# A change to a kernel

A Trainium2 kernel in Tile for eight cores. Each change is traced through the code before it is run; then its result is given, and at the end why.

## The inputs

From the reference program:

~~~python
kernel_name = 'mk_decoder_preln_d1_seqx_r4_aa304b'
~~~

The reference program's inputs, by name, type and shape, before any split over the cores:

~~~text
x: bfloat16 [16, 256, 512]
ctx_2048: bfloat16 [16, 256, 512]
L0_attn_qkv_w: bfloat16 [3072, 512]
L0_attn_qkv_b: bfloat16 [3072]
L0_attn_out_w: bfloat16 [512, 2048]
L0_attn_out_b: bfloat16 [512]
L0_attn_sinks: bfloat16 [32]
L0_xattn_ssm_kernel: bfloat16 [32, 512]
L0_xattn_D: bfloat16 [32]
L0_ffn_factors: bfloat16 [8, 512, 512]
L0_ffn_bias: bfloat16 [512]
~~~

## The kernel

This version passes the check below. Lines that stand in the diff are not repeated here, as marked.

~~~python
import contextlib
import math
import ml_dtypes
import numpy as np
import concourse.bass as bass
import concourse.tile as tile
from concourse import mybir
BF = mybir.dt.bfloat16
F32 = mybir.dt.float32
ALU = mybir.AluOpType
ACTF = mybir.ActivationFunctionType
AX = mybir.AxisListType
EPS = 1e-5
HI, LO = 1e26, 1e-26
def input_shard_spec():
# ... lines 16 to 24 stand in the diff
def _rope_tables():
    HD, T = 64, 256
    freq = 150000.0 ** (np.arange(0, HD, 2, dtype=np.float32) / HD)
    conc = 0.1 * math.log(32.0) + 1.0
    d_half = HD // 2
    low = d_half * math.log(256 / (32.0 * 2 * math.pi)) / math.log(150000.0)
    high = d_half * math.log(256 / (1.0 * 2 * math.pi)) / math.log(150000.0)
    interp = 1.0 / (32.0 * freq)
    extrap = 1.0 / freq
    ramp = np.clip((np.arange(d_half, dtype=np.float32) - low) / (high - low), 0.0, 1.0)
    mask = 1.0 - ramp
    inv = interp * (1.0 - mask) + extrap * mask
    fr = np.outer(np.arange(T, dtype=np.float32), inv)
    cos = (np.cos(fr) * conc).astype(np.float32).T
    sin = (np.sin(fr) * conc).astype(np.float32).T
    cos = np.tile(cos, (4, 1))
    sin = np.tile(sin, (4, 1))
    return cos, sin
def _consts():
    ident = np.eye(128, dtype=np.float32)
    perm = np.zeros((128, 128), np.float32)
    for r in range(8):
# ... lines 47 to 60 stand in the diff
        R[32 + f, f] = 1.0
    R2 = np.kron(np.eye(2, dtype=np.float32), R)
# ... lines 63 to 69 stand in the diff
    outs = [v[tuple(slice(None) for _ in v.shape)] for v in outs]
    x, ctx = ins["x"], ins["ctx_2048"]
    qkv_w, qkv_b = ins["L0_attn_qkv_w"], ins["L0_attn_qkv_b"]
    out_w, out_b = ins["L0_attn_out_w"], ins["L0_attn_out_b"]
    sinks, ssm, Dv = ins["L0_attn_sinks"], ins["L0_xattn_ssm_kernel"], ins["L0_xattn_D"]
    fac, fbias = ins["L0_ffn_factors"], ins["L0_ffn_bias"]
    out = outs[0]
    G8 = [list(range(8))]
    cst_np = _consts().astype(ml_dtypes.bfloat16)
    cst_dram = nc.inline_tensor(cst_np, name="cst")
    with contextlib.ExitStack() as es:
        P1 = es.enter_context(tc.tile_pool(name="p1", bufs=1))
        PS = es.enter_context(tc.tile_pool(name="ps_s", bufs=2, space=bass.MemoryType.PSUM))
        PA = es.enter_context(tc.tile_pool(name="ps_a", bufs=4, space=bass.MemoryType.PSUM))
        W2 = es.enter_context(tc.tile_pool(name="w2", bufs=2))
        W4 = es.enter_context(tc.tile_pool(name="w4", bufs=4))
        W8 = es.enter_context(tc.tile_pool(name="w8", bufs=8))
        W1 = es.enter_context(tc.tile_pool(name="w1", bufs=1))
        DR = es.enter_context(tc.tile_pool(name="dr", bufs=1, space=bass.MemoryType.DRAM))
        K1 = tc.tile_pool(name="k1", bufs=1)
        K1c = K1.__enter__()
        def psum(shape, dt=F32, tag="ps"):
            return PA.tile(shape, dt, name="ps", tag=tag)
        def rev(a, n, w):
# ... lines 94 to 128 stand in the diff
        rr = cst[:, 384:512]
        cos = cst[:, 512:768][:, None, :].broadcast_to([128, 2, 256])
# ... lines 131 to 137 stand in the diff
                out=b2d[0:16, s * 64 : s * 64 + 64],
                in_=bass.AP(
                    tensor=qkv_b.tensor, offset=qkv_b.offset + s * 256, ap=[[512, 4], [64, 4], [1, 64]]
                ),
            )
        nc.sync.dma_start(
# ... lines 144 to 151 stand in the diff
            )
            return t_
        vb = bcast_row("vb", qkv_b, 2560, 512)
        snk = bcast_row("snk", sinks, 0, 32)
        WC = [P1.tile([128, 8, 4, 128], BF, name=f"WC{i}", tag=f"big{i}") for i in range(3)]
        OWT = P1.tile([128, 8, 2, 512], BF, name="OWT")
        FA = P1.tile([128, 8, 4, 64], BF, name="FA")
        wt_my = [K1c.tile([128, 4, 128], BF, name=f"wt_my{i}") for i in range(3)]
        owt_my = K1c.tile([128, 2, 512], BF, name="owt_my")
        f_my = K1c.tile([128, 4, 64], BF, name="f_my")
        ps = psum([128, 4, 128], BF)
        for k in range(4):
            nc.tensor.transpose(ps[:, k, :], w_sb[:, 2, k * 128 : k * 128 + 128], ident)
        nc.scalar.copy(out=wt_my[2][:], in_=ps[:])
        for s in range(2):
            ps = psum([128, 4, 128], BF)
            for k in range(4):
                nc.tensor.transpose(ps[:, k, :], w_sb[:, s, k * 128 : k * 128 + 128], ident)
# ... lines 170 to 179 stand in the diff
        with tc.collective(
            replica_groups=G8, shared_outs=[w[:] for w in WC], sems=3
# ... lines 182 to 193 stand in the diff
                    nc.tensor.transpose(ps[:, t, :], ow_sb[:, t, j * 128 : j * 128 + 128], ident)
                nc.scalar.copy(out=owt_my[:, j, :], in_=ps[:].rearrange("p a b -> p (a b)"))
            psf = psum([128, 256])
            for r in range(8):
                nc.tensor.matmul(
                    psf[:], lhsT=ident, rhs=f_sb[:, r].rearrange("p a b -> p (a b)"),
                    start=(r == 0), stop=(r == 7),
                )
            nc.scalar.mul(out=f_my[:].rearrange("p a b -> p (a b)"), in_=psf[:], mul=1.0 / math.sqrt(8.0))
            with tc.collective(replica_groups=G8, shared_outs=[OWT[:], FA[:]], sems=2) as cc:
                for i, (dst, src) in enumerate(((OWT, owt_my), (FA, f_my))):
                    cc.wait_inc(cc.sems[i], send(cc, i, dst, src), acquire=[dst[:]])
        mhalf = P1.tile([128, 2], F32, name="mhalf")
        nc.vector.memset(mhalf[:], -0.5)
        def ln_stats(srcs):
            n = len(srcs)
            mv = W4.tile([128, 2, 2], F32, name="mv", tag="mv")
            for i, src in enumerate(srcs):
                st = W4.tile([128, 6], F32, name="st", tag="st")
                nc.vector.bn_stats(out=st[:], in_=src)
                nc.vector.bn_aggr(out=mv[:, i, :], in_=st[:])
            rs = W4.tile([128, 2], F32, name="rs", tag="rs")
            nc.gpsimd.tensor_scalar(
                out=rs[:, 0:n], in0=mv[:, 0:n, 1], scalar1=EPS, scalar2=None, op0=ALU.add)
            nc.gpsimd.tensor_tensor(out=rs[:, 0:n], in0=rs[:, 0:n], in1=mhalf[:, 0:n], op=ALU.pow)
            return mv, rs
        def ln_apply(dst, src, mv, rs, i):
            nc.vector.tensor_scalar(
                out=dst, in0=src, scalar1=mv[:, i, 0:1], scalar2=rs[:, i : i + 1],
                op0=ALU.subtract, op1=ALU.mult)
        xnT = P1.tile([128, 4, 512], BF, name="xnT")
        def ln1(b):
            mv, rs = ln_stats([x_sb[:, 2 * b, :], x_sb[:, 2 * b + 1, :]])
            for i in range(2):
                t = 2 * b + i
                xn = W2.tile([128, 512], BF, name="xn", tag="xn")
                ln_apply(xn[:], x_sb[:, t, :], mv, rs, i)
                ps = psum([128, 4, 128], BF)
                for k in range(4):
                    nc.tensor.transpose(ps[:, k, :], xn[:, k * 128 : k * 128 + 128], ident)
                nc.vector.tensor_copy(out=xnT[:, :, t * 128 : t * 128 + 128], in_=ps[:])
        Y = P1.tile([128, 4, 4, 5, 128], BF, name="Y")
        def conv_in(tt):
            ps = psum([128, 4, 128], BF)
            for t in range(4):
                nc.tensor.transpose(ps[:, t, :], ctx_sb[:, tt, t * 128 : t * 128 + 128], perm)
            cT = W2.tile([128, 4, 192], BF, name="cT", tag="cT")
            nc.scalar.copy(out=cT[:, :, 0:128], in_=ps[:])
            nc.vector.tensor_copy(out=cT[:, :, 128:192], in_=ps[:, :, 0:64])
            kv = W2.tile([128, 4, 5, 128], BF, name="kv", tag="kv")
            c = cT[:]
            for d in range(5):
                nc.vector.tensor_tensor(
                    out=kv[:, :, d, :], in0=c[:, :, 0:128], in1=c[:, :, d * 16 : d * 16 + 128], op=ALU.mult)
            return kv
        def conv(tt, kv):
            z = tt % 2
            for u in range(4):
                for h2 in range(2):
                    py = psum([128, 320])
                    for t in range(u + 1):
                        dl = u - t
                        nc.tensor.matmul(
                            py[:].rearrange("p (c r) -> p c r", r=8),
                            lhsT=T[:, 2 * z + h2, 384 - dl * 128 : 512 - dl * 128],
                            rhs=kv[:, t].rearrange("p d (i h r) -> p h (d i) r", h=2, r=8)[:, h2],
                            start=(t == 0), stop=(t == u))
                    nc.scalar.copy(
                        out=Y[:, tt, u].rearrange("p d (i h r) -> p h (d i) r", h=2, r=8)[:, h2],
                        in_=py[:].rearrange("p (c r) -> p c r", r=8))
        bcol = P1.tile([128, 20], F32, name="bcol")
        esk = P1.tile([128, 32], F32, name="esk")
        def biases():
            psb = psum([128, 20], BF)
            nc.tensor.transpose(psb[:], b2d[:], ident[0:20, 0:20])
            nc.vector.tensor_copy(out=bcol[:], in_=psb[:])
            nc.scalar.activation(out=esk[:], in_=snk[:], func=ACTF.Exp)
        V = P1.tile([128, 4, 8, 65], BF, name="V")
        nc.vector.memset(V[:, :, :, 64:65], 1.0)
        KR = P1.tile([128, 4, 512], BF, name="KR")
        RK = P1.tile([128, 4, 512], BF, name="RK")
        def vproj(t):
            ps = psum([128, 512])
            for k in range(4):
                nc.tensor.matmul(
                    ps[:].rearrange("p (g c) -> p g c", g=4), lhsT=xnT[:, k, t * 128 : t * 128 + 128],
                    rhs=WC[2][:].rearrange("p (g e) k c -> p g e k c", e=2)[:, :, 1, k, :],
                    start=(k == 0), stop=(k == 3))
            nc.vector.tensor_tensor(
                out=V[:, t, :, 0:64], in0=ps[:].rearrange("p (g d) -> p g d", g=8),
                in1=vb[:].rearrange("p (g d) -> p g d", g=8), op=ALU.add)
        def proj2(b, tiles):
            ps = psum([128, 2, 256])
            for i, (wc, slot, _) in enumerate(tiles):
                for k in range(4):
                    nc.tensor.matmul(ps[:, i, :], lhsT=WC[wc][:, slot, k, :],
                                     rhs=xnT[:, k, b * 256 : b * 256 + 256],
                                     start=(k == 0), stop=(k == 3))
            raw = W4.tile([128, 2, 256], BF, name="raw", tag="raw")
            for i, (_, _, bi) in enumerate(tiles):
                nc.scalar.activation(
                    out=raw[:, i, :], in_=ps[:, i, :], func=ACTF.Identity, bias=bcol[:, bi : bi + 1])
            c = W8.tile([128, 2, 256], BF, name="c", tag="c")
            s = W8.tile([128, 2, 256], BF, name="s", tag="s")
            nc.vector.tensor_tensor(out=c[:], in0=raw[:], in1=cos, op=ALU.mult)
            nc.vector.tensor_tensor(out=s[:], in0=raw[:], in1=sin, op=ALU.mult)
            return c, s
        def kproj(b):
            kk = [proj2(b, [(2, 2 * g, 16 + g) for g in (2 * h, 2 * h + 1)]) for h in range(2)]
            yield
            for h in range(2):
                kc, ks = kk[h]
                for dst, w_, r_, a_ in ((KR, rT, ks, kc), (RK, rr, kc, ks)):
                    p1 = psum([128, 2, 256])
                    nc.tensor.matmul(p1[:].rearrange("p a b -> p (a b)"), lhsT=w_,
                                     rhs=r_[:].rearrange("p a b -> p (a b)"), start=True, stop=True)
                    nc.vector.tensor_tensor(
# ... lines 311 to 397 stand in the diff
            mv, rs = ln_stats([xin])
            ln_apply(rev(xn[:], 4, 128), xin.rearrange("p (u l) -> p u l", u=4), mv, rs, 0)
            ps = psum([128, 4, 128], BF)
            for u in range(4):
                nc.tensor.transpose(ps[:, u, :], xn[:, u * 128 : u * 128 + 128], perm)
            qT = W2.tile([128, 4, 192], BF, name="qT", tag="qT")
            nc.scalar.copy(out=qT[:, :, 0:128], in_=ps[:])
            nc.scalar.copy(out=qT[:, :, 128:192], in_=ps[:, :, 0:64])
            pr = L1.tile([128, 8, 4, 128], BF, name="pr", tag="pr")
            px = psum([128, 512])
            nc.tensor.matmul(px[:], lhsT=perm, rhs=xin, start=True, stop=False)
            for e in range(5):
                nc.vector.tensor_tensor(
                    out=pr[:, e], in0=Y[:, t, :, e, :], in1=qT[:, :, e * 16 : e * 16 + 128], op=ALU.mult)
            for d in range(1, 4):
                e, n = 8 - d, 16 * d
                nc.vector.tensor_tensor(
                    out=pr[:, e, :, n:128], in0=Y[:, t, :, d, 0 : 128 - n], in1=qT[:, :, 0 : 128 - n],
                    op=ALU.mult)
                nc.vector.tensor_tensor(
                    out=pr[:, e, :, 0:n], in0=Y[:, t, :, d, 128 - n : 128], in1=qT[:, :, 128 - n : 128],
                    op=ALU.mult)
            for e in range(8):
                for u in range(4):
                    nc.tensor.matmul(
                        px[:, u * 128 : u * 128 + 128], lhsT=pr[:, e, u, :], rhs=anti,
                        start=False, stop=(u == 3 and e == 7))
            xn = W2.tile([128, 512], BF, name="xn", tag="xn")
            mv, rs = ln_stats([px[:]])
            ln_apply(xn[:], px[:], mv, rs, 0)
            x3 = W2.tile([128, 512], BF, name="x3", tag="x3")
            nc.scalar.copy(out=x3[:], in_=px[:])
            return xn, x3
        def p2b(t, xn, x3):
            ps = psum([128, 4, 128], BF)
            for k in range(4):
                nc.tensor.transpose(ps[:, k, :], xn[:, k * 128 : k * 128 + 128], permT)
            xT = W2.tile([128, 4, 128], BF, name="xT", tag="xT")
            nc.scalar.copy(out=xT[:], in_=ps[:])
            pf = psum([128, 512])
            nc.tensor.matmul(pf[:], lhsT=permT, rhs=x3[:], start=True, stop=False)
            for k in range(4):
                nc.tensor.matmul(pf[:].rearrange("p (r e) -> p r e", r=8), lhsT=xT[:, k, :],
# ... lines 441 to 447 stand in the diff
                cc.wait_inc(cc.sems[0], inc, acquire=[gat[:]])
            for sl in range(8):
                eng = nc.sync if (sl % 2 or t < 2) else nc.scalar
# ... lines 451 to 461 stand in the diff
            bad = W1.tile([128, 1], BF, name="bad", tag="bad")
            nc.vector.scalar_tensor_tensor(
# ... lines 464 to 473 stand in the diff
            for m in range(4):
                ps = psum([128, 256])
                for k in range(4):
                    nc.tensor.matmul(
                        ps[:], lhsT=dyn(WC[m % 2][:], 2, m // 2)[:, 0, k, :],
                        rhs=xnT[:, k, b * 256 : b * 256 + 256], start=(k == 0), stop=(k == 3))
                raw = W1.tile([128, 256], BF, name="fraw", tag="fraw")
                nc.vector.tensor_tensor(
                    out=raw[:], in0=ps[:], in1=dyn(bcol[:], 4, m).broadcast_to([128, 256]), op=ALU.add)
                q = W4.tile([128, 2, 256], BF, name="fq", tag="fq")
                nc.vector.tensor_tensor(out=q[:, 0], in0=raw[:], in1=cos[:, 0], op=ALU.mult)
                nc.vector.tensor_tensor(out=q[:, 1], in0=raw[:], in1=sin[:, 0], op=ALU.mult)
                Q.append(q)
            krg = W1.tile([128, 256], BF, name="krg", tag="krg")
            rkg = W1.tile([128, 256], BF, name="rkg", tag="rkg")
            nc.vector.tensor_copy(out=krg[:], in_=dyn(KR[:], 1)[:, 0, b * 256 : b * 256 + 256])
# ... lines 490 to 503 stand in the diff
                        nc.tensor.matmul(sp[:, 0:nk], lhsT=Q[m][pr, 0, qq], rhs=krg[pr, 0:nk],
                                         start=True, stop=False)
                        nc.tensor.matmul(sp[:, 0:nk], lhsT=Q[m][pr, 1, qq], rhs=rkg[pr, 0:nk],
                                         start=False, stop=True)
                        lg = W1.tile([128, 256], F32, name="lg", tag="lg")
                        nc.scalar.activation(out=lg[:, 0:nk], in_=sp[:, 0:nk], func=ACTF.Copy, scale=0.125)
                        nc.gpsimd.affine_select(
                            out=lg[:, nk - 128 : nk], in_=lg[:, nk - 128 : nk], pattern=[[-1, 128]],
                            compare_op=ALU.is_ge, fill=-3e38, base=0, channel_multiplier=1)
                        if hq:
                            nc.gpsimd.affine_select(
                                out=lg[:, 0:128], in_=lg[:, 0:128], pattern=[[1, 128]],
                                compare_op=ALU.is_gt, fill=-3e38, base=0, channel_multiplier=-1)
                        nm = W1.tile([128, 1], F32, name="nm", tag="nm")
                        nc.vector.tensor_reduce(out=nm[:], in_=lg[:, 0:nk], axis=AX.X, op=ALU.max, negate=True)
                        nc.scalar.activation(out=lg[:, 0:nk], in_=lg[:, 0:nk], func=ACTF.Exp, bias=nm[:, 0:1])
                        dn = W1.tile([128, 2], F32, name="dn", tag="dn")
                        nc.vector.tensor_reduce(out=dn[:, 0:1], in_=lg[:, 0:nk], axis=AX.X, op=ALU.add)
                        nc.scalar.activation(
                            out=dn[:, 1:2], in_=sk[:, 4 * s + m : 4 * s + m + 1], func=ACTF.Exp, bias=nm[:, 0:1])
                        rc = W1.tile([128, 1], F32, name="rc", tag="rc")
                        nc.vector.tensor_tensor(out=rc[:], in0=dn[:, 0:1], in1=dn[:, 1:2], op=ALU.add)
                        nc.vector.reciprocal(out=rc[:], in_=rc[:])
                        eb = W1.tile([128, 256], BF, name="eb", tag="eb")
                        nc.vector.tensor_scalar(
                            out=eb[:, 0:nk], in0=lg[:, 0:nk], scalar1=rc[:, 0:1], scalar2=None, op0=ALU.mult)
                        tp = psum([128, 2, 128], BF)
                        for k in range(hq + 1):
                            nc.tensor.transpose(tp[:, k, :], eb[:, k * 128 : k * 128 + 128], ident)
                        et = W1.tile([128, 2, 128], BF, name="et", tag="et")
                        nc.vector.tensor_copy(out=et[:, 0 : hq + 1, :], in_=tp[:, 0 : hq + 1, :])
                        o = psum([128, 64])
                        for k in range(hq + 1):
                            nc.tensor.matmul(o[:], lhsT=et[:, k, :], rhs=vg[:, k, :],
# ... lines 538 to 563 stand in the diff
        vproj(0)
        vproj(1)
        kp0 = kproj(0)
        next(kp0)
        Q = qproj(0, 0)
# ... lines 569 to 612 stand in the diff
~~~

## The check

Each version is built for the chip and then run in the instruction-level simulator with its race detector on. The run must end, and the outputs must be finite and agree with the reference within bounds. A version can fail by a data race, a semaphore race, a deadlock, NaN or inf, wrong values, a read of memory that it has not written, or a refusal by the build. The simulator fills memory that was never written with NaN and refuses most reads of bytes that still belong to an earlier tile. Tile gives a tile its slot at its first write; tiles of one tag take their slots in the order in which the code first writes them, while other ready work may be reordered; a deadlock over slots is found when the kernel is built.

## Change 1, to the kernel above

~~~diff
--- before.py
+++ after.py
@@ -16,9 +16,6 @@
     c = ("core_a", "core_b", "hbm")
     return {
         "x": (c, None, None),
-        "ctx_2048": (None, c, None),
-        "L0_xattn_ssm_kernel": (c, None),
-        "L0_xattn_D": (c,),
         "L0_attn_out_w": (None, c),
         "L0_ffn_factors": (None, None, c),
     }
@@ -47,14 +44,6 @@
         for h in range(2):
             for i in range(8):
                 perm[r * 16 + h * 8 + i, i * 16 + h * 8 + r] = 1.0
-    pz = []
-    for f in range(2):
-        for z in range(2):
-            a = np.zeros((128, 128), np.float32)
-            for sl in range(4):
-                for r in range(16):
-                    a[sl * 32 + z * 16 + r, (f * 4 + sl) * 16 + r] = 1.0
-            pz.append(a)
     R = np.zeros((64, 64), np.float32)
     for f in range(32):
         R[f, 32 + f] = -1.0
@@ -63,7 +52,7 @@
     rT = R2.T.copy()
     rr = R2.copy()
     cos, sin = _rope_tables()
-    return np.concatenate([ident, perm, rT, rr, cos, sin, ident[::-1], perm.T] + pz, axis=1)
+    return np.concatenate([ident, perm, rT, rr, cos, sin, ident[::-1], perm.T], axis=1)
 def kernel(tc, ins, outs):
     nc = tc.nc
     ins = {k: v[tuple(slice(None) for _ in v.shape)] for k, v in ins.items()}
@@ -94,35 +83,39 @@
             return bass.AP(tensor=a.tensor, offset=a.offset + w - 1, ap=[list(a.ap[0]), [w, n], [-1, w]])
         cst = P1.tile([128, cst_np.shape[1]], BF, name="cst")
         nc.scalar.dma_start(out=cst[:, 0:256], in_=cst_dram[:, 0:256])
-        w_sb = K1c.tile([128, 3, 512], BF, name="w_sb")
+        w_sb = K1c.tile([128, 3, 512], BF, name="w_sb", tag="w_sb")
         pid = nc.scalar.partition_id()
         G_, e_ = pid // 2, pid % 2
         nc.scalar.dma_start(out=w_sb[:, 2, :], in_=qkv_w[bass.ds(G_ * 128 + e_ * 512 + 2048, 128), :])
         nc.scalar.dma_start(out=w_sb[:, 0, :], in_=qkv_w[bass.ds(G_ * 512 + e_ * 128, 128), :])
         nc.scalar.dma_start(out=w_sb[:, 1, :], in_=qkv_w[bass.ds(G_ * 512 + e_ * 128 + 256, 128), :])
         k_sb = K1c.tile([4, 512], BF, name="k_sb")
-        nc.sync.dma_start(out=k_sb[:], in_=ssm[:, :])
         d_sb = K1c.tile([4, 1], BF, name="d_sb")
-        nc.sync.dma_start(out=d_sb[:], in_=Dv.rearrange("(h o) -> h o", o=1))
+        ps_ = nc.sync.partition_id()
+        for z in range(2):
+            nc.sync.dma_start(out=k_sb[2 * z : 2 * z + 2, :], in_=ssm[bass.ds(ps_ * 2 + 16 * z, 2), :])
+        dv2 = Dv.rearrange("(h o) -> h o", o=1)
+        for z in range(2):
+            nc.sync.dma_start(out=d_sb[2 * z : 2 * z + 2, :], in_=dv2[bass.ds(ps_ * 2 + 16 * z, 2), :])
         ctx_sb = K1c.tile([128, 4, 512], BF, name="ctx_sb")
-        cx = ctx.rearrange("(r b) (z p) d -> b z r p d", b=2, z=2)
         for tt in range(4):
-            nc.sync.dma_start(out=ctx_sb[:, tt, :], in_=cx[tt // 2, tt % 2])
+            src = ctx[:, bass.ds(pid * 16 + 128 * (tt % 2), 16), :].rearrange("(r b) p d -> b r p d", b=2)
+            nc.scalar.dma_start(out=ctx_sb[:, tt, :], in_=src[tt // 2])
+        x_sb = P1.tile([128, 4, 512], BF, name="x_sb")
+        xf = x.rearrange("b (f p) d -> p (b f) d", p=128)
+        nc.sync.dma_start(out=x_sb[:, 0:2, :], in_=xf[:, 0:2, :])
         kp = K1c.tile([4, 640], BF, name="kp")
         nc.vector.memset(kp[:, 512:640], 0.0)
         nc.vector.tensor_copy(out=kp[:, 0:512], in_=rev(k_sb[:], 1, 512))
         nc.vector.tensor_tensor(out=kp[:, 511:512], in0=k_sb[:, 0:1], in1=d_sb[:], op=ALU.add)
         kp_dram = DR.tile([4, 640], BF, name="kp_dram")
         nc.sync.dma_start(out=kp_dram[:, :], in_=kp[:])
-        x_sb = P1.tile([128, 4, 512], BF, name="x_sb")
-        xf = x.rearrange("b (f p) d -> p (b f) d", p=128)
-        for b in range(2):
-            nc.sync.dma_start(out=x_sb[:, 2 * b : 2 * b + 2, :], in_=xf[:, 2 * b : 2 * b + 2, :])
         T = K1c.tile([128, 4, 512], BF, name="T")
         kt = kp_dram[:, :]
         nc.sync.dma_start(
             out=T[:], in_=bass.AP(tensor=kt.tensor, offset=kt.offset, ap=[[1, 128], [640, 4], [1, 512]]))
         nc.sync.dma_start(out=cst[:, 256:], in_=cst_dram[:, 256:])
+        nc.sync.dma_start(out=x_sb[:, 2:4, :], in_=xf[:, 2:4, :])
         ident = cst[:, 0:128]
         perm = cst[:, 128:256]
         rT = cst[:, 256:384]
@@ -131,7 +124,6 @@
         sin = cst[:, 768:1024][:, None, :].broadcast_to([128, 2, 256])
         anti = cst[:, 1024:1152]
         permT = cst[:, 1152:1280]
-        pz = [[cst[:, 1280 + (f * 2 + z) * 128 : 1408 + (f * 2 + z) * 128] for z in range(2)] for f in range(2)]
         b2d = K1c.tile([20, 128], BF, name="b2d")
         for s in range(2):
             nc.sync.dma_start(
@@ -144,8 +136,9 @@
             out=b2d[16:20, :],
             in_=bass.AP(tensor=qkv_b.tensor, offset=qkv_b.offset + 2048, ap=[[128, 4], [1, 128]]),
         )
-        def bcast_row(name, src, off, n):
-            t_ = P1.tile([128, n], BF, name=name)
+        def bcast_row(name, src, off, n, t_=None):
+            if t_ is None:
+                t_ = P1.tile([128, n], BF, name=name)
             nc.sync.dma_start(
                 out=t_[:],
                 in_=bass.AP(tensor=src.tensor, offset=src.offset + off, ap=[[0, 128], [1, n]]),
@@ -170,10 +163,8 @@
             for m in range(2):
                 nc.vector.tensor_copy(
                     out=wt_my[m][:, :, s * 64 : s * 64 + 64], in_=ps[:, :, m * 64 : m * 64 + 64])
-        ow_sb = K1c.tile([128, 4, 256], BF, name="ow_sb")
+        ow_sb = K1c.tile([128, 4, 256], BF, name="ow_sb", tag="w_sb")
         f_sb = K1c.tile([128, 8, 4, 64], BF, name="f_sb")
-        nc.gpsimd.tensor_copy(out=ow_sb[:, 0, 0:1], in_=wt_my[2][:, 0, 0:1])
-        nc.gpsimd.tensor_copy(out=f_sb[:, :, 0, 0], in_=wt_my[1][:, 0, 0:8])
         def send(cc, i, dst, src):
             return cc.remote_dma_broadcast_einops(
                 dst[:], src[:], remote_sem=cc.sems[i], repeat="R p k c -> S p R k c")
@@ -182,12 +173,21 @@
         ) as cc:
             for i, (dst, src) in enumerate(((WC[2], wt_my[2]), (WC[0], wt_my[0]), (WC[1], wt_my[1]))):
                 cc.wait_inc(cc.sems[i], send(cc, i, dst, src), acquire=[dst[:]])
-        nc.sync.dma_start(out=ow_sb[:], in_=out_w.rearrange("(t p) d -> p t d", p=128))
-        ob = bcast_row("ob", out_b, 0, 512)
-        for r in range(8):
-            nc.sync.dma_start(out=f_sb[:, r], in_=fac[r].rearrange("(k p) e -> p k e", p=128))
-        fb = bcast_row("fb", fbias, 0, 512)
+        ob = P1.tile([128, 512], BF, name="ob")
+        fb = P1.tile([128, 512], BF, name="fb")
+        def late_loads(gate):
+            nc.gpsimd.tensor_copy(out=ow_sb[:, 0, 0:1], in_=gate[:, 0:1])
+            nc.gpsimd.tensor_copy(out=f_sb[:, :, 0, 0], in_=gate[:, 0:8])
+            nc.gpsimd.tensor_copy(out=ob[:, 0:1], in_=gate[:, 0:1])
+            nc.gpsimd.tensor_copy(out=fb[:, 0:1], in_=gate[:, 0:1])
+            nc.sync.dma_start(out=ow_sb[:], in_=out_w.rearrange("(t p) d -> p t d", p=128))
+            bcast_row("ob", out_b, 0, 512, ob)
+            for r in range(8):
+                nc.sync.dma_start(out=f_sb[:, r], in_=fac[r].rearrange("(k p) e -> p k e", p=128))
+            bcast_row("fb", fbias, 0, 512, fb)
         def late_weights():
+            for t in range(4):
+                nc.gpsimd.tensor_tensor(out=x_sb[:, t, :], in0=x_sb[:, t, :], in1=ob[:], op=ALU.add)
             for j in range(2):
                 ps = psum([128, 4, 128], BF)
                 for t in range(4):
@@ -311,87 +311,76 @@
                         out=dst[:, 2 * h : 2 * h + 2, b * 256 : b * 256 + 256], in0=p1[:], in1=a_[:],
                         op=ALU.add)
         def qproj(b, g):
-            Q = {}
-            for m0 in range(2):
-                c, s = proj2(b, [(m0, 2 * g + m // 2, 4 * g + m) for m in (m0, m0 + 2)])
-                for i in range(2):
-                    Q[m0 + 2 * i] = (c[:, i, :], s[:, i, :])
-            return Q
-        DEN = [P1.tile([128, 2, 32], F32, name=f"den{b}") for b in range(2)]
+            return [proj2(b, [(i, 2 * g + m // 2, 4 * g + m) for m in (i, i + 2)]) for i in range(2)]
+        DEN = [[P1.tile([128, 32], F32, name=f"den{b}{hq}") for hq in range(2)] for b in range(2)]
         AT = [P1.tile([128, 16, 2, 128], BF, name=f"AT{b}") for b in range(2)]
-        def scores(b, g, Q):
+        def causal(v):
+            nc.gpsimd.affine_select(
+                out=v, in_=v, pattern=[[0, 2], [0, 2], [1, 128]],
+                compare_op=ALU.is_ge, fill=0.0, base=0, channel_multiplier=-1)
+        def window(v):
+            nc.gpsimd.affine_select(
+                out=v, in_=v, pattern=[[0, 2], [0, 2], [-1, 128]],
+                compare_op=ALU.is_gt, fill=0.0, base=0, channel_multiplier=1)
+        def scores(b, g, hq, Q):
             PT = []
-            for m in range(4):
-                qc, qs = Q[m]
+            for i in range(2):
+                qc, qs = Q[i]
+                nr = hq + 1
                 S = PS.tile([128, 2, 512], F32, name="S", tag="S")
                 for s in range(2):
                     pr = slice(s * 64, s * 64 + 64)
-                    for (k0, q0, n, o) in ((0, 0, 256, 0), (128, 128, 128, 256)):
-                        kk = slice(b * 256 + k0, b * 256 + k0 + 128)
-                        qq = slice(q0, q0 + n)
-                        nc.tensor.matmul(S[:, s, o : o + n], lhsT=KR[pr, g, kk], rhs=qc[pr, qq],
-                                         start=True, stop=False)
-                        nc.tensor.matmul(S[:, s, o : o + n], lhsT=RK[pr, g, kk], rhs=qs[pr, qq],
-                                         start=False, stop=True)
-                pt = W8.tile([128, 2, 384], BF, name="pt", tag="pt")
-                nc.scalar.activation(out=pt[:], in_=S[:, :, 0:384], func=ACTF.Exp, scale=0.125)
-                v = pt[:].rearrange("p s (r q) -> p s r q", r=3)
-                nc.gpsimd.affine_select(
-                    out=v[:, :, 0::2, :], in_=v[:, :, 0::2, :], pattern=[[0, 2], [0, 2], [1, 128]],
-                    compare_op=ALU.is_ge, fill=0.0, base=0, channel_multiplier=-1)
-                nc.gpsimd.affine_select(
-                    out=v[:, :, 1, :], in_=v[:, :, 1, :], pattern=[[0, 2], [-1, 128]],
-                    compare_op=ALU.is_gt, fill=0.0, base=0, channel_multiplier=1)
+                    for r in range(nr):
+                        kk = slice(b * 256 + r * 128, b * 256 + r * 128 + 128)
+                        qq = slice(hq * 128, hq * 128 + 128)
+                        o = S[:, s, r * 256 : r * 256 + 256].rearrange("p (m q) -> p m q", m=2)
+                        nc.tensor.matmul(o, lhsT=KR[pr, g, kk], rhs=qc[pr, :, qq], start=True, stop=False)
+                        nc.tensor.matmul(o, lhsT=RK[pr, g, kk], rhs=qs[pr, :, qq], start=False, stop=True)
+                pt = W4.tile([128, 2, nr, 2, 128], BF, name="pt", tag=f"pt{hq}")
+                nc.scalar.activation(
+                    out=pt[:].rearrange("p s r m q -> p s (r m q)"), in_=S[:, :, 0 : nr * 256],
+                    func=ACTF.Exp, scale=0.125)
+                causal(pt[:, :, hq])
+                if hq:
+                    window(pt[:, :, 0])
                 PT.append(pt)
             return PT
-        def at_view(b, g, f, n=4):
-            return AT[b][:, 4 * g : 4 * g + n, :, f * 64 : f * 64 + 64].rearrange(
-                "p c z (s r) -> p c s z r", r=16)
-        def pv(b, g, PT):
-            A = W2.tile([128, 2, 512], BF, name="A", tag="A")
-            for hq in range(2):
-                for s in range(2):
-                    O = psum([128, 4, 65])
-                    for m in range(4):
-                        v0 = V[:, b * 2, 2 * g + s, :]
-                        v1 = V[:, b * 2 + 1, 2 * g + s, :]
-                        if hq == 0:
-                            nc.tensor.matmul(O[:, m, :], lhsT=PT[m][:, s, 0:128], rhs=v0, start=True, stop=True)
-                        else:
-                            nc.tensor.matmul(O[:, m, :], lhsT=PT[m][:, s, 128:256], rhs=v0, start=True, stop=False)
-                            nc.tensor.matmul(O[:, m, :], lhsT=PT[m][:, s, 256:384], rhs=v1, start=False, stop=True)
-                    h0 = 8 * g + 4 * s
-                    den = DEN[b][:, hq, h0 : h0 + 4]
-                    nc.vector.tensor_tensor(out=den, in0=O[:, :, 64], in1=esk[:, h0 : h0 + 4], op=ALU.add)
-                    rec = W4.tile([128, 4], F32, name="rec", tag="rec")
-                    nc.vector.reciprocal(out=rec[:], in_=den)
-                    nc.vector.tensor_tensor(
-                        out=A[:, hq, s * 256 : s * 256 + 256].rearrange("p (m d) -> p m d", m=4),
-                        in0=O[:, :, 0:64], in1=rec[:, :, None].broadcast_to([128, 4, 64]), op=ALU.mult)
-                ps = psum([128, 4, 128], BF)
-                for c in range(4):
-                    nc.tensor.transpose(ps[:, c, :], A[:, hq, c * 128 : c * 128 + 128], ident)
-                for z in range(2):
-                    (nc.scalar.copy if z else nc.vector.tensor_copy)(
-                        out=at_view(b, g, hq)[:, :, :, z, :],
-                        in_=ps[:].rearrange("p c (s z r) -> p c s z r", z=2, r=16)[:, :, :, z, :])
+        def pv(b, g, hq, PT):
+            A = W4.tile([128, 512], BF, name="A", tag="A")
+            for s in range(2):
+                O = psum([128, 4, 65])
+                for m in range(4):
+                    for r in range(hq + 1):
+                        nc.tensor.matmul(
+                            O[:, m, :], lhsT=PT[m % 2][:, s, r, m // 2, :], rhs=V[:, b * 2 + r, 2 * g + s, :],
+                            start=(r == 0), stop=(r == hq))
+                h0 = 8 * g + 4 * s
+                den = DEN[b][hq][:, h0 : h0 + 4]
+                nc.vector.tensor_tensor(out=den, in0=O[:, :, 64], in1=esk[:, h0 : h0 + 4], op=ALU.add)
+                rec = W4.tile([128, 4], F32, name="rec", tag="rec")
+                nc.vector.reciprocal(out=rec[:], in_=den)
+                nc.vector.tensor_tensor(
+                    out=A[:, s * 256 : s * 256 + 256].rearrange("p (m d) -> p m d", m=4),
+                    in0=O[:, :, 0:64], in1=rec[:, :, None].broadcast_to([128, 4, 64]), op=ALU.mult)
+            ps = psum([128, 4, 128], BF)
+            for c in range(4):
+                nc.tensor.transpose(ps[:, c, :], A[:, c * 128 : c * 128 + 128], ident)
+            (nc.scalar.copy if hq else nc.vector.tensor_copy)(
+                out=AT[b][:, 4 * g : 4 * g + 4, hq, :], in_=ps[:])
         xr = [P1.tile([128, 512], BF, name=f"xr{t}") for t in range(4)]
-        def outproj(b):
-            for z in range(2):
-                po = psum([128, 512])
-                for f in range(2):
-                    nc.tensor.matmul(po[:], lhsT=pz[f][z], rhs=x_sb[:, b * 2 + f, :], start=(f == 0), stop=False)
-                for c in range(16):
-                    nc.tensor.matmul(po[:], lhsT=AT[b][:, c, z, :], rhs=OWT[:, c // 2, c % 2, :],
-                                     start=False, stop=(c == 15))
-                x2 = W2.tile([128, 512], BF, name="x2", tag="x2")
-                nc.vector.tensor_tensor(out=x2[:], in0=po[:], in1=ob[:], op=ALU.add)
-                r_ = xr[b * 2 + z]
-                with tc.collective(replica_groups=G8, shared_outs=[r_[:]], sems=1) as cc:
-                    inc = cc.remote_dma_broadcast_einops(
-                        r_[:], x2[:], remote_sem=cc.sems[0], rearrange="R (S p) f -> S (R p) f")
-                    cc.wait_inc(cc.sems[0], inc, acquire=[r_[:]])
-        ov = out.rearrange("(r b) (s z p) d -> b z s r p d", b=2, s=8, z=2)
+        def outproj(b, z):
+            po = psum([128, 512])
+            for c in range(16):
+                nc.tensor.matmul(po[:], lhsT=AT[b][:, c, z, :], rhs=OWT[:, c // 2, c % 2, :],
+                                 start=(c == 0), stop=(c == 15))
+            x2 = W2.tile([128, 512], BF, name="x2", tag="x2")
+            nc.vector.tensor_tensor(out=x2[:], in0=po[:], in1=x_sb[:, 2 * b + z, :], op=ALU.add)
+            r_ = xr[b * 2 + z]
+            with tc.collective(replica_groups=G8, shared_outs=[r_[:]], sems=1) as cc:
+                inc = cc.remote_dma_broadcast_einops(
+                    r_[:], x2[:], remote_sem=cc.sems[0], rearrange="R (S p) f -> S (R p) f")
+                cc.wait_inc(cc.sems[0], inc, acquire=[r_[:]])
+        ov = out.rearrange("(r b) (z s p) d -> b z s r p d", b=2, s=8, z=2)
         def p2a(t):
             xin = xr[t][:]
             xn = W2.tile([128, 512], BF, name="xn", tag="xn")
@@ -441,7 +430,7 @@
                                  rhs=FA[:, :, k, :], start=False, stop=(k == 3))
             y = W2.tile([128, 512], BF, name="y", tag="y")
             nc.vector.tensor_tensor(out=y[:], in0=pf[:], in1=fb[:], op=ALU.add)
-            gat = (P1 if t else L2).tile([128, 8, 512], BF, name=f"gat{t}", tag=f"big{t - 1}")
+            gat = (P1 if t > 1 else L2).tile([128, 8, 512], BF, name=f"gat{t}", tag=f"big{t % 2}")
             with tc.collective(replica_groups=G8, shared_outs=[gat[:]], sems=1) as cc:
                 inc = cc.remote_dma_broadcast_einops(
                     gat[:], y[:], remote_sem=cc.sems[0], repeat="R p f -> S p R f")
@@ -451,11 +440,17 @@
                 eng.dma_start(out=ov[t // 2, t % 2, sl], in_=gat[:, sl, :])
         ones = P1.tile([128, 1], BF, name="ones")
         nc.vector.memset(ones[:], 1.0)
-        def flag(b):
-            d = DEN[b][:].rearrange("p a h -> p (a h)")
+        def flag(b, hqs):
             mx = W1.tile([128, 2], F32, name="mx", tag="mx")
-            nc.vector.tensor_reduce(out=mx[:, 0:1], in_=d, axis=AX.X, op=ALU.max)
-            nc.vector.tensor_reduce(out=mx[:, 1:2], in_=d, axis=AX.X, op=ALU.min)
+            d = DEN[b][hqs[0]][:]
+            if len(hqs) > 1:
+                dd = W1.tile([128, 2, 32], F32, name="dd", tag="dd")
+                for i, op in enumerate((ALU.max, ALU.min)):
+                    nc.vector.tensor_tensor(out=dd[:, i, :], in0=d, in1=DEN[b][1][:], op=op)
+                    nc.vector.tensor_reduce(out=mx[:, i : i + 1], in_=dd[:, i, :], axis=AX.X, op=op)
+            else:
+                nc.vector.tensor_reduce(out=mx[:, 0:1], in_=d, axis=AX.X, op=ALU.max)
+                nc.vector.tensor_reduce(out=mx[:, 1:2], in_=d, axis=AX.X, op=ALU.min)
             ok = W1.tile([128, 2], F32, name="ok", tag="ok")
             nc.vector.tensor_scalar(out=ok[:, 0:1], in0=mx[:, 0:1], scalar1=HI, scalar2=None, op0=ALU.is_le)
             nc.vector.tensor_scalar(out=ok[:, 1:2], in0=mx[:, 1:2], scalar1=LO, scalar2=None, op0=ALU.is_ge)
@@ -464,10 +459,10 @@
                 out=bad[:], in0=ok[:, 0:1], scalar=ok[:, 1:2], in1=ones[:], op0=ALU.mult, op1=ALU.not_equal)
             pb = psum([1, 1])
             nc.tensor.matmul(pb[:], lhsT=bad[:], rhs=ones[:], start=True, stop=True)
-            fl = P1.tile([1, 1], mybir.dt.int32, name=f"fl{b}")
+            fl = P1.tile([1, 1], mybir.dt.int32, name=f"fl{b}{hqs[0]}")
             nc.vector.tensor_copy(out=fl[:], in_=pb[:])
             return fl
-        def safe_attention(b, g):
+        def safe_attention(b, hqs, g):
             def dyn(t, mul, add=0):
                 return t[:, bass.ds(g * mul + add, 1)]
             Q = []
@@ -490,14 +485,14 @@
             nc.vector.tensor_copy(out=rkg[:], in_=dyn(RK[:], 1)[:, 0, b * 256 : b * 256 + 256])
             sk = W1.tile([128, 8], F32, name="sk", tag="sk")
             nc.vector.tensor_copy(out=sk[:], in_=snk[:, bass.ds(g * 8, 8)])
-            A = W2.tile([128, 2, 512], BF, name="A", tag="A")
+            A = W1.tile([128, 2, 512], BF, name="fA", tag="fA")
             for s in range(2):
                 pr = slice(s * 64, s * 64 + 64)
                 vg = W1.tile([128, 2, 64], BF, name="vg", tag="vg")
                 for k in range(2):
                     nc.vector.tensor_copy(out=vg[:, k, :], in_=dyn(V[:, b * 2 + k], 2, s)[:, 0, 0:64])
                 for m in range(4):
-                    for hq in range(2):
+                    for hq in hqs:
                         nk = 128 * (hq + 1)
                         qq = slice(hq * 128, hq * 128 + 128)
                         sp = psum([128, 256])
@@ -538,26 +533,24 @@
                                              start=(k == 0), stop=(k == hq))
                         nc.vector.tensor_copy(
                             out=A[:, hq, s * 256 + m * 64 : s * 256 + m * 64 + 64], in_=o[:])
-            for hq in range(2):
+            for hq in hqs:
                 for c in range(4):
                     ps = psum([128, 128], BF)
                     nc.tensor.transpose(ps[:], A[:, hq, c * 128 : c * 128 + 128], ident)
-                    nc.vector.tensor_copy(
-                        out=dyn(AT[b][:], 4, c)[:, 0, :, hq * 64 : hq * 64 + 64].rearrange(
-                            "p z (s r) -> p s z r", r=16),
-                        in_=ps[:].rearrange("p (s z r) -> p s z r", z=2, r=16))
+                    nc.vector.tensor_copy(out=dyn(AT[b][:], 4, c)[:, 0, hq, :], in_=ps[:])
         ENG = [mybir.EngineType.PE, mybir.EngineType.Activation, mybir.EngineType.DVE, mybir.EngineType.Pool, mybir.EngineType.SP]
-        def guard(b, fl):
+        def guard(b, hqs, fl):
             rv = nc.values_load(fl[0:1, 0:1], engines=ENG, min_val=0, max_val=128)
             with tc.If(rv != 0):
                 with tc.For_i(0, 4) as g:
-                    safe_attention(b, g)
+                    safe_attention(b, hqs, g)
         def run(gen):
             for _ in gen:
                 pass
         kv = [conv_in(0)]
         ln1(0)
         kv.append(conv_in(1))
+        late_loads(kv[1][:, 0, 0, :])
         ln1(1)
         biases()
         conv(0, kv[0])
@@ -569,44 +562,58 @@
         run(kp0)
         kv.append(conv_in(2))
         conv(1, kv[1])
-        units = [(b, g) for b in range(2) for g in range(4)]
         hold = {}
-        for u, (b, g) in enumerate(units):
-            PT = scores(b, g, Q)
-            if u == 2:
+        for g in range(4):
+            P0 = scores(0, g, 0, Q)
+            P1_ = scores(0, g, 1, Q)
+            if g == 2:
                 vproj(2)
                 vproj(3)
                 kp1 = kproj(1)
                 next(kp1)
-            if u + 1 < 8:
-                Q = qproj(*units[u + 1])
-            if u == 2:
+            Q = qproj(0, g + 1) if g < 3 else qproj(1, 0)
+            if g == 2:
                 run(kp1)
-            pv(b, g, PT)
-            if u == 0:
+            pv(0, g, 0, P0)
+            pv(0, g, 1, P1_)
+            if g == 0:
                 conv(2, kv[2])
                 kv.append(conv_in(3))
                 late_weights()
-            if u == 1:
+            if g == 1:
                 conv(3, kv[3])
                 K1.__exit__(None, None, None)
-                L1 = es.enter_context(tc.tile_pool(name="l1", bufs=2, reuse_waits="tile"))
+                L1 = es.enter_context(tc.tile_pool(name="l1", bufs=1, reuse_waits="tile"))
                 L2 = es.enter_context(tc.tile_pool(name="l2", bufs=1, reuse_waits="tile"))
-            if u == 3:
-                fl = flag(0)
-            if u == 4:
-                guard(0, fl)
-                outproj(0)
-            if u == 5:
+        fl = flag(0, (0, 1))
+        QQ = [Q]
+        for g in range(4):
+            P0 = scores(1, g, 0, QQ[g])
+            if g < 3:
+                QQ.append(qproj(1, g + 1))
+            pv(1, g, 0, P0)
+            if g == 0:
+                guard(0, (0, 1), fl)
+                outproj(0, 0)
+                outproj(0, 1)
+            if g == 2:
                 hold[0] = p2a(0)
-            if u == 6:
+            if g == 3:
                 hold[1] = p2a(1)
                 p2b(0, *hold[0])
-        fl = flag(1)
-        p2b(1, *hold[1])
-        guard(1, fl)
-        outproj(1)
-        h2 = p2a(2)
+        fl = flag(1, (0,))
+        for g in range(4):
+            P1_ = scores(1, g, 1, QQ[g])
+            if g == 1:
+                p2b(1, *hold[1])
+                guard(1, (0,), fl)
+                outproj(1, 0)
+            pv(1, g, 1, P1_)
+            if g == 3:
+                hold[2] = p2a(2)
+        fl = flag(1, (1,))
+        guard(1, (1,), fl)
+        outproj(1, 1)
+        p2b(2, *hold[2])
         h3 = p2a(3)
-        p2b(2, *h2)
         p2b(3, *h3)
~~~

### Trace

1. Hunks in order.
- Shard spec: `ctx_2048`, `L0_xattn_ssm_kernel` and `L0_xattn_D` leave the sharded set.
- `_consts`: the `pz` blocks go; `cst` has 1280 columns.
- Loads: `w_sb` gets tag `w_sb`; `k_sb`, `d_sb`, `ctx_sb` load by core id; `x_sb` in two halves.
- `pz` slicing goes; `bcast_row` takes an optional tile.
- `ow_sb` joins tag `w_sb`; `late_loads` holds the late DMAs and gate writes; `late_weights` adds `ob` into `x_sb`.
- `DEN`, `scores`, `pv`, `outproj`, `ov` split by query half; `qproj` returns a list of two tile pairs.
- `gat` tags change; L1 goes from 2 buffers to 1.
- `flag`, `safe_attention`, `guard` take `hqs`; fallback `A` becomes `fA` in W1.
- The main schedule is rewritten.

2. Constants. ident, perm, rT, rr are 512 columns, cos and sin 512 more, anti and permT 256: 1280. `permT = cst[:, 1152:1280]` ends there, and no reader of `pz` survives in `outproj`. Closed.

3. Does token ownership agree everywhere? Context core s, half z now loads `pid * 16 + 128 * (tt % 2)`, 16 tokens; core 7, z=1 ends at 112+128+16=256, in bounds. `outproj` row p of half z is token z*128+p, and `"R (S p) f -> S (R p) f"` gives core S tokens z*128+16S+0..15. The store uses `(z s p)` with the same order. All three agree.

4. Do the conv kernels follow that order? A head spans 8 tokens (32 heads over 256). Core s, half z, sub-half h2 is head 16z+2s+h2. `ssm[bass.ds(ps_ * 2 + 16 * z, 2), :]` fills rows 2z, 2z+1, and `conv` reads `T[:, 2 * z + h2, ...]`. Core 7, z=1 reads rows 30 and 31. `dv2` uses the same indices. All four rows of `k_sb` and `d_sb` are written before `rev(k_sb[:], 1, 512)`. The register belongs to `nc.sync` where sync issues and to `nc.scalar` for the context. The order holds.

5. Late loads. `ow_sb` shares the single `w_sb` slot. Its first write, `nc.gpsimd.tensor_copy(out=ow_sb[:, 0, 0:1], ...)`, comes after all `w_sb` transposes in the code, and those need only `w_sb`, `ident` and psum, so the release cannot depend on `ow_sb`. The gate is `kv[1][:, 0, 0, :]`, a [128,128] view written by `conv_in(1)`; `gate[:, 0:8]` matches `f_sb[:, :, 0, 0]`, [128,8]. `ob` and `fb` are then overwritten in full by DMA, write after write, which Tile tracks. GPSIMD operands are all SBUF, so the PSUM ban does not touch them.

6. `x_sb[:, t, :] + ob` is in place. Could it reach `ln1`? Both `ln1` calls precede `late_weights()` in the code (g == 0 of the first loop), so the later write waits for their reads. `outproj` reads `x_sb[:, 2 * b + z, :]` after it and no longer adds `ob`: added once. The extra bf16 rounding is of the order of other roundings on this path.

7. Scores, hq=0: `S[:, s, 0:256]` viewed [2,128]; hq=1 adds r=1 at columns 256:512. Each `s` is one 2 KiB bank, N=256. The r=1 `start=True` clears bits of the bank after r=0 has stopped, which leaves its data, as the Trainium skill's PSUM page states. Row halves 0–63 and 64–127 write different banks, so the row-tile collision does not arise. `rhs=qc[pr, :, qq]` is [64,2,128].

8. Masks. `causal(pt[:, :, hq])` keeps q >= k on the diagonal block. `window(pt[:, :, 0])` at hq=1 keeps k > q, a distance of 128+q-k < 128. Both views are [128,2,2,128] and match pattern [2],[2],[128].

9. `pv`. Query m is in tile i=m%2 at position m//2, since `qproj` lists `(i, i + 2)`; `PT[m % 2][:, s, r, m // 2, :]` agrees. For m=3, hq=1: PT[1], position 1, r=0 start, r=1 stop. The copy into `AT[b][:, 4 * g : 4 * g + 4, hq, :]` is [128,4,128], and `outproj` reads `AT[b][:, c, z, :]` with z as the query half. The fallback's `[:, 0, hq, :]` writes the same places.

10. Slots. Second-phase Q: 4 groups × 2 = 8 `c` and 8 `s` tiles, exactly W8's 8 buffers. No `proj2` follows QQ[3], and all earlier Q and K tiles have their readers earlier in the code. pt0 and pt1 hold 2 of 4 per call. `xn` has 2 slots: p2a(0) leaves one held; p2a(1)'s first `xn` takes the other and is released by its transposes; its second takes that one. p2b(0) and p2b(1) then free both before p2a(2). `x3` holds at most 2. `pr` with one buffer is written and read inside one p2a. No cycle.

11. `gat2` and `gat3` take P1's big0 and big1, the slots of WC[0] and WC[1]. Their last readers are in `guard(1, (1,), fl)`, which precedes `p2b(2, ...)`. `gat0` and `gat1` have L2 tags of their own. The remote writes go through `tc.collective` with `acquire=[gat[:]]`.

12. Space, in bytes per partition with 32-byte padding.
- P1: 113152.
- W2: 2048+3072+10240+3072+4×2048 = 26624.
- W4: mv, st, rs, rec 512; raw 4096; pt0 4096; pt1 8192; A 4096; fq 4096 = 25088.
- W8: 16384.
- W1: 6368 including `fA` 2048 and `dd` 256.
- K1: 23584; L1+L2: 8192+16384 = 24576; the larger counts.

Sum: 212192. The Trainium skill's SBUF page gives about 208 KiB. It fits by about 600. The old version, with K1 at 25632, summed to about 211936, so growth is 256. PSUM stays 4+4 banks.

13. Flags. `flag(0, (0, 1))` merges both `DEN` halves by max and min; `flag(1, (0,))` runs after all four `pv(1, g, 0)`, and `flag(1, (1,))` after all `pv(1, g, 1)`. Names fl00, fl10, fl11 differ. In the fallback, `fA[:, hq]` is read only for the `hqs` written. `P1_` does not shadow pool `P1`. Each guard precedes its `outproj`.

14. Weighing. No fault followed from any step. The riskiest access is the regrouped token ownership, closed by `ov = out.rearrange("(r b) (z s p) d -> b z s r p d", ...)` agreeing with the context offset and the kernel rows. The narrow points are the margin of about 600 bytes and the exactly filled W8. The forecast is a pass.

Verdict before the run: it passes the check (chance of passing: 83 in 100).

### Result

The version passed the check.

## Why change 1 passed

A near version deadlocked:

~~~text
concourse.bass_interp.DeadlockException: Deadlock detected!
Tile gat1_2377 (needed by I-2378, InstRemoteDMABroadcastHostgenTriggerAnt from kernel.py::434) is waiting for a slot of tag 'big0' of pool 'p1' (bufs=1); all of that tag's slots are held by WC0_161.
If the tiles on a line above must be live at the same time, raise bufs= for their tag or give some of them another tag.
Core 0, ins I-2380, InstRemoteDMABroadcastHostgenTriggerAnt from kernel.py::435 deadlocked waiting for instruction I-2378, InstRemoteDMABroadcastHostgenTriggerAnt from kernel.py::434 to complete in instruction I-2380
[cut]
~~~

From that version to this one:

~~~diff
--- before.py
+++ after.py
@@ -431,5 +431,5 @@
             y = W2.tile([128, 512], BF, name="y", tag="y")
             nc.vector.tensor_tensor(out=y[:], in0=pf[:], in1=fb[:], op=ALU.add)
-            gat = (P1 if t else L2).tile([128, 8, 512], BF, name=f"gat{t}", tag=f"big{t - 1}")
+            gat = (P1 if t > 1 else L2).tile([128, 8, 512], BF, name=f"gat{t}", tag=f"big{t % 2}")
             with tc.collective(replica_groups=G8, shared_outs=[gat[:]], sems=1) as cc:
                 inc = cc.remote_dma_broadcast_einops(
@@ -584,5 +584,5 @@
                 conv(3, kv[3])
                 K1.__exit__(None, None, None)
-                L1 = es.enter_context(tc.tile_pool(name="l1", bufs=2, reuse_waits="tile"))
+                L1 = es.enter_context(tc.tile_pool(name="l1", bufs=1, reuse_waits="tile"))
                 L2 = es.enter_context(tc.tile_pool(name="l2", bufs=1, reuse_waits="tile"))
         fl = flag(0, (0, 1))
@@ -613,7 +613,7 @@
                 hold[2] = p2a(2)
         fl = flag(1, (1,))
-        p2b(2, *hold[2])
         guard(1, (1,), fl)
         outproj(1, 1)
+        p2b(2, *hold[2])
         h3 = p2a(3)
         p2b(3, *h3)
~~~

The place most likely to break is the slots that `gat` tiles borrow from `WC`. `guard` reads `WC[m % 2]`, so WC[0] and WC[1] stay live until `guard(1, (1,), fl)`. Here `(P1 if t > 1 else L2)` with `tag=f"big{t % 2}"` gives gat0 and gat1 their own L2 slots. Only gat2 and gat3 take 'big0' and 'big1' of P1, and `p2b(2, *hold[2])` stands after that guard.

The near version put gat1 in P1's 'big0' and called `p2b(2, *hold[2])` before the last guard. Its message says gat1_2377 waits for 'big0', held by WC0_161.

Likely the cycle closes so: outproj(1, 0)'s broadcast stays behind gat1's, so xr[2] never arrives. `cc.wait_inc` holds no engine itself, but p2a(2)'s reads of xr[2], its `acquire` buffer, wait for the announced count. p2a(2)'s PSUM tiles cannot be written, and the `pb` of `flag(1, (1,))` follows them in tag "ps". The last guard never runs, and WC0 is not released. The message prints only the first links.

The kernel before the change also had gat1 in 'big0' ahead of `guard(1, fl)`. Its flag needed nothing from that broadcast, so the guard could likely go first. Of the deciding rule, slots held until the last reader and first writes in tag order, the order comes from the stated check; the message shows WC0_161 still holding the slot.

On a chip. No chip run of this version is shown, and a pass in the simulator leaves that open.

The trace in hindsight. The forecast was right. Step 11 decided it: gat2 and gat3 follow the last readers of WC[0] and WC[1], and gat0 and gat1 have L2 tags. 

Recounted: P1 113152, W2 26624, W4 25088, W8 16384, W1 6368 and L1+L2 24576 add to 212192, about 600 below the limit of about 212,800; the former version gives 211936. W8's `c` and `s` each hold 8 tiles in the second phase.

The pass settles the narrow margin and the W8 fill in step 10. Step 14 names token ownership as riskiest; the run confirms it but the near version's failure lay in the slots of step 11. Steps 3 and 4 took the token and head layout from the printed views, without the reference.

To carry over. When a guard that rereads weights is split and moved later, check each tile that reuses the weights' slot: its first write must not be one that the last guard, through its flag or PSUM tag order, waits for.
